# A change to a kernel

A Trainium2 kernel in raw Bass. Each change is traced through the code before it is run; then its result is given, and at the end why.

## The inputs

The reference program's inputs, by name, type and shape:

~~~text
x: float32 [4096, 128]
adj: float32 [4096, 4096]
L0_gnn_W1: float32 [128, 128]
L0_gnn_b1: float32 [128]
L0_gnn_W2: float32 [128, 128]
L0_gnn_b2: float32 [128]
L1_gnn_ff0_w: float32 [2, 128, 128]
L1_gnn_ff1_w: float32 [2, 128, 128]
L1_gnn_attn_w: float32 [2, 256]
L1_gnn_g1: float32 [128]
L1_gnn_b1: float32 [128]
L1_gnn_g2: float32 [128]
L1_gnn_b2: float32 [128]
~~~

## The kernel

This version passes the check below. Parts that the changes do not touch are left out, as marked.

~~~python
import math
from contextlib import ExitStack
import concourse.bass as bass
from concourse import mybir
F32 = mybir.dt.float32
BF16 = mybir.dt.bfloat16
U8 = mybir.dt.uint8
I32 = mybir.dt.int32
ALU = mybir.AluOpType
ACT = mybir.ActivationFunctionType
AX_X = mybir.AxisListType.X
P = 128
GW = 512
BPG = GW // P
WIDE = 1024
JB = 2
# ... lines 17 to 19 left out
LN_EPS = 1e-5
# ... lines 21 to 37 left out
def build(nc, t, out):
    N, C = t["adj"].shape[0], t["W1"].shape[0]
    K = (t["weights"].shape[1] - C - 6) // (3 * C + 2)
    B = N // P
    NG = N // GW
# ... lines 43 to 46 left out
    GB = WIDE // P
    NC = B // JB
# ... lines 49 to 52 left out
    s_dram = nc.dram_tensor("s_src", [K, N], F32).ap()
    ctx = ExitStack()
    with ctx:
        block_scope = ctx
        def sb(name, shape, dtype, scope=None):
            return (scope or block_scope).enter_context(nc.sbuf_tensor(name, shape, dtype))
        def sem(name):
            return block_scope.enter_context(nc.semaphore(name))
        W = sb("W", [P, 4, B, C], F32)
# ... lines 62 to 69 left out
        ident = sb("ident", [P, P], F32)
        ident_u8 = sb("ident_u8", [P, P], U8)
        wa = sb("wa", [P, K * 2], F32)
        wag = sb("wag", [P, K * 2], F32)
# ... lines 74 to 81 left out
        half = sb("half", [P, B], F32)
# ... lines 83 to 86 left out
        eps_all = sb("eps_all", [P, B], F32)
        g_mean = sb("g_mean", [P, K, C], F32)
        wag_mean = sb("wag_mean", [P, K * 2], F32)
        small = sb("small", [P, 16], F32)
# ... lines 91 to 96 stand in the diff
        span = sb("span", [P, 2 * K], F32)
        early_st = sb("early_st", [P, GB], F32)
        early_rows = sb("early_rows", [GB, P], F32)
        highest = sb("highest", [2 * K, 1], F32)
        top_diag = sb("top_diag", [2 * K, 2 * K], F32)
        Rrow = sb("Rrow", [P, 2, WIDE], F32)
# ... lines 103 to 132 left out
        x1 = W[:, X1, :, :]
        xT0 = W[:, Z0, :, :].rearrange("p b c -> p (b c)")
        colacc = xT0
        raw_sums = xT0
# ... lines 137 to 161 left out
        ps = ctx.enter_context(nc.psum_tensor("ps", [P, 8, GW], F32))
        def sems(names):
            return [sem(name) for name in names.split()]
        x_loaded = [sem(f"x_loaded{k}") for k in range(XP)]
        first_loaded, consts, skip_loaded, ident_ready, zeros_ready, skip_step, skip_ready = sems(
            "first_loaded consts skip_loaded ident_ready zeros_ready skip_step skip_ready")
        near_loaded = [sem(f"near_loaded{s}") for s in range(RING)]
        row_loaded = sems("row_loaded0 row_loaded1")
        half_loaded = sems("half_loaded0 half_loaded1")
        col_loaded = [sem(f"col_loaded{s}") for s in range(RING)]
        mask_stored = sems("mask_stored0 mask_stored1")
# ... lines 173 to 186 stand in the diff
            "first_capped first_row first_relu first_masked half_relu half_masked early_step early_ready early_turned early_copied early_stored")
        span_turned, top_step, top_done = sems("span_turned top_step top_done")
        mix_turned, mixT_ready, mix_done, mix_ready, z_done, z_read = sems(
            "mix_turned mixT_ready mix_done mix_ready z_done z_read")
        span_step, span_ready, npass_step, npass_ready = sems("span_step span_ready npass_step npass_ready")
        gref_step, below_ready, inside_step, exp_ready, weigh_step, yw_ready = sems(
            "gref_step below_ready inside_step exp_ready weigh_step yw_ready")
        row_in, row_capped, row_ready, relu_made, t_made, chunk_done = sems(
            "row_in row_capped row_ready relu_made t_made chunk_done")
        ref_step, drop_ready, factor_ready, kept = sems("ref_step drop_ready factor_ready kept")
        num_copied, fold_done, fold_read, inv_ready, att_made, squared, rs_step, rs_ready = sems(
            "num_copied fold_done fold_read inv_ready att_made squared rs_step rs_ready")
        y_scaled, y_ready, exp_y_ready, part_summed, sum_ready = sems(
            "y_scaled y_ready exp_y_ready part_summed sum_ready")
        fin_stats, fin_moments, fin_step, fin_scaled, fin_shifted, out_ready, stored = sems(
            "fin_stats fin_moments fin_step fin_scaled fin_shifted out_ready stored")
        act_gate, dve_gate, pool_gate, sp_gate = sems("act_gate dve_gate pool_gate sp_gate")
        half_done, tail_mixed, tail_stats, tail_moments, tail_step, tail_scaled, tail_shifted, tail_written, tail_ready = sems(
# ... lines 205 to 216 left out
        def group(k):
            return slice(k * BPG, (k + 1) * BPG)
        def cols(k, n=P):
            return slice(k * n, (k + 1) * n)
# ... lines 221 to 226 left out
        BANK_ORDER = list(range(1, NG)) + [0]
# ... lines 228 to 234 left out
        def near_groups(b):
            h = b // HB2
            return [range(h * NG // 2, (h + 1) * NG // 2), range((1 - h) * NG // 2, (2 - h) * NG // 2)]
        WEIGHTS_AT = B - RING
# ... lines 239 to 245 stand in the diff
        EARLY = 6
# ... lines 247 to 252 stand in the diff
            return colbuf[:, n - AHEAD, :], ROUNDS * RING + AHEAD + n - AHEAD
        def head_slice(tensor, h):
            return tensor[:, bass.ds(h, 1), :].rearrange("p o n -> p (o n)")
        def blocks_of(k, part=None):
            lo = k * GB + (0 if part is None else part * BPG)
            return slice(lo, lo + (GB if part is None else BPG))
        def half_of(part):
            return slice(part * BPG, (part + 1) * BPG)
# ... lines 261 to 265 left out
        PIECES = [slice(0, BPG), slice(BPG, BPG + 2), slice(BPG + 2, GB)]
# ... lines 267 to 271 left out
        def _(sp):
            for k in range(XP):
                sp.dma_start(xT0[:, cols(k, N // XP)], t["xT"][:, cols(k, N // XP)]).then_inc(x_loaded[k], 16)
            for b in range(B):
# ... lines 276 to 280 left out
                sp.wait_ge(pe_block, b + 1)
# ... lines 282 to 292 left out
            sp.dma_start(raw_sums, t["xT"]).then_inc(skip_loaded, 16)
            def reload(u, b, turn):
                sp.wait_ge(pe_block, turn + (1 + MASK_CREDIT))
                sp.wait_ge(mask_made, turn + (1 + MASK_CREDIT))
# ... lines 297 to 328 left out
            for n in range(LATE):
                turn = B - LATE + n
                sp.wait_ge(mask_made, turn + (1 + MASK_CREDIT))
                sp.dma_start(dram_block(mask_dram, late(n)[1]), mtile[:, turn % SN, :]).then_inc(mask_stored[turn % SN], 16)
            sp.wait_ge(early_stored, 16)
            source_row(0, 0)
            sp.wait_ge(agg_done, 2 * NG)
# ... lines 336 to 349 left out
            for n, own in enumerate(PIECES):
# ... lines 351 to 355 left out
        def _(pool):
            pool.memset(ident[:, :], 0.0).then_inc(ident_ready, 1)
            pool.memset(half[:, :], -0.5).then_inc(ident_ready, 1)
            pool.wait_ge(ident_ready, 2)
            pool.affine_select(out=ident[:, :], in_=ident[:, :], compare_op=ALU.not_equal, fill=1.0, base=0,
# ... lines 361 to 366 stand in the diff
            pool.memset(mixed[:, :, 2 * C:2 * C + 1], 1.0 / C).then_inc(consts_ready, 1)
            def spread_scale(b):
                pool.wait_ge(diag_ready, b + 1)
                pool.partition_all_reduce(dinv_row[:, cols(b)], diag[:, b % RING, :], P, bass.bass_isa.ReduceOp.add)\
                    .then_inc(dinv_ready, 1)
# ... lines 372 to 385 left out
            pool.partition_all_reduce(wag_mean[:, :], wag[:, :], P, bass.bass_isa.ReduceOp.add).then_inc(consts_ready, 1)
# ... lines 387 to 391 left out
            pool.wait_ge(dinv_ready, B)
            for k in range(NG):
                own = raw_sums[:, cols(k, GW)]
                pool.tensor_scalar(own, own, b2_col, None, ALU.add).then_inc(skip_step, 1)
                pool.wait_ge(skip_step, k + 1)
                pool.tensor_tensor(own, own, dinv_row[:, cols(k, GW)], ALU.mult).then_inc(skip_ready, 1)
            done = [0]
            def pstep(instruction):
                done[0] += 1
                instruction.then_inc(pool_step, 1)
                pool.wait_ge(pool_step, done[0])
# ... lines 403 to 420 stand in the diff
                pool.sem_inc(pool_gate, 1)
                pool.tensor_scalar(rs[:, half_of(part)], sumsq[:, half_of(part)], 1.0 / C, LN_EPS, ALU.mult, ALU.add)\
                    .then_inc(rs_step, 1)
                pool.wait_ge(rs_step, at_turn(u + 1))
                pool.tensor_tensor(rs[:, half_of(part)], rs[:, half_of(part)], half[:, 0:BPG], ALU.pow).then_inc(rs_ready, 1)
            def final_scale(f):
                pool.wait_ge(fin_moments, at_turn(f + 1))
                pool.sem_inc(pool_gate, 1)
                pool.tensor_scalar(fin_scale[:, :], fin_mv[:, :, 1], LN_EPS, 1.0, ALU.add, ALU.mult).then_inc(fin_step, 1)
                pool.wait_ge(fin_step, at_turn(f + 1))
                pool.tensor_tensor(fin_scale[:, :], fin_scale[:, :], half[:, 0:GB], ALU.pow).then_inc(fin_scaled, 1)
# ... lines 432 to 442 left out
            def tail_row_scale(n):
# ... lines 444 to 446 left out
                pool.tensor_scalar(rs[:, own], sumsq[:, own], 1.0 / C, LN_EPS, ALU.mult, ALU.add).then_inc(rs_step, 1)
                pool.wait_ge(rs_step, at_turn(last_phase * 2 + (n + 1)))
                pool.tensor_tensor(rs[:, own], rs[:, own], half[:, own], ALU.pow).then_inc(rs_ready, 1)
# ... lines 450 to 453 left out
            for n, own in enumerate(PIECES):
                pool.wait_ge(tail_moments, n + 1)
                pool.tensor_scalar(tail_scale[:, own], tail_mv[:, own, 1], LN_EPS, 1.0, ALU.add, ALU.mult).then_inc(tail_step, 1)
                pool.wait_ge(tail_step, n + 1)
                pool.tensor_tensor(tail_scale[:, own], tail_scale[:, own], half[:, own], ALU.pow).then_inc(tail_scaled, 1)
        @block.scalar
        def _(act):
# ... lines 461 to 465 left out
            for k in range(NG):
                act.wait_ge(xw_done, k + 1)
                act.activation(xw_g[:, group(k), :].rearrange("p b c -> p (b c)"), ps[:, k, :], ACT.Copy).then_inc(xw_ready, 1)
# ... lines 469 to 477 left out
            for k in range(NG):
                act.wait_ge(h_summed, k + 1)
                act.activation(hT[:, k % HB, :], hT[:, k % HB, :], ACT.Relu).then_inc(hT_ready, 1)
            act.wait_ge(weights_done, 1)
            for head in range(K):
                at = (1 - head) * C
                act.activation(mixed[:, head, at:at + C], ps[:, 0, cols(head)], ACT.Copy).then_inc(weights_read, 1)
            act.activation(wa[:, :], ps[:, 0, K * C:K * (C + 2)], ACT.Copy).then_inc(weights_read, 1)
            act.wait_ge(g_ready, NG)
            def supply(turn, u, b):
                act.wait_ge(pe_block, turn + (MASK_CREDIT - 1))
                act.activation(stat[:, u, :], block_of(xw_g, b), ACT.Copy).then_inc(g_copied, 1)
            def store_mask(turn, b, tile):
                act.wait_ge(mask_made, turn + (1 + MASK_CREDIT))
                act.dma_start(dram_block(mask_dram, b), mtile[:, tile, :]).then_inc(mask_stored[tile], 16)
            for turn, (u, b) in enumerate(FIRST_TURNS):
# ... lines 494 to 500 left out
            def read_z(r):
                act.wait_ge(z_done, r + 1)
                act.wait_ge(scale_ready, r // 2 + 1)
                for i in range(2):
                    b = 2 * r + i
                    last = act.activation(W[:, Z0:Z1 + 1:2, b, :],
# ... lines 507 to 516 stand in the diff
            read_z(1)
            act.wait_ge(mix_done, 1)
# ... lines 519 to 525 stand in the diff
                act.activation(s_rows[:, :], ps[0:K * B, 6, P:2 * P], ACT.Copy).then_inc(s_copied, 1)
                act.wait_ge(s_copied, 1)
                act.dma_start(s_dram.rearrange("k (b p) -> (k b) p", p=P)[GB:K * B, :], s_rows[GB:K * B, :]).then_inc(s_stored, 16)
            def turn_weights(q):
                if not isinstance(q, int):
                    act.wait_ge(relu_made, at_turn(q * (G * NC)))
                act.wait_ge(below_ready, at_turn(q + 1))
                act.activation(ratio[:, :], below[:, :], ACT.Exp, scale=1.0 - SLOPE)
                act.activation(weight[:, :], below[:, :], ACT.Exp, scale=SLOPE).then_inc(exp_ready, 1)
                act.wait_ge(exp_ready, at_turn(q + 1))
            def exp_row(ph, slot):
                act.wait_ge(row_capped, at_turn(ph + 1))
                act.activation(Rrow[:, slot, :], Rrow[:, slot, :], ACT.Exp, scale=1.0 - SLOPE).then_inc(row_ready, 1)
            def relus(q, g, c):
                at = q * (G * NC) + (g * NC + c)
                act.wait_ge(chunk_done, at_turn(at + 1))
                if c == 0:
                    act.wait_ge(row_ready, at_turn(q * G + (g + 1)))
                for j in range(JB):
                    last = act.activation(T[:, c % TS, j, :], Rrow[:, g % 2, :], ACT.Relu,
                                          scale=ratio[:, c * JB + j:c * JB + j + 1], bias=small[:, 8:9])
                last.then_inc(relu_made, 1)
            def exp_half_row(part):
                act.wait_ge(*((first_capped, 1) if part == 0 else (row_capped, 1)))
                own = Rrow[:, 0, cols(part, GW)]
                act.activation(own, own, ACT.Exp, scale=1.0 - SLOPE).then_inc(first_row if part == 0 else row_ready, 1)
            def relu_quarter(n):
                j, part = QUARTERS[n]
                act.wait_ge(first_row if part == 0 else row_ready, 1)
                act.activation(T[:, 0, j, cols(part, GW)], Rrow[:, 0, cols(part, GW)], ACT.Relu,
                               scale=ratio[:, j:j + 1], bias=small[:, 8:9])\
                    .then_inc(first_relu if n < len(QUARTERS) - 1 else relu_made, 1)
            def relu_halves(c):
                for j in range(JB):
                    act.activation(T[:, c % TS, j, :], Rrow[:, 0, :], ACT.Relu, scale=ratio[:, c * JB + j:c * JB + j + 1],
                                   bias=small[:, 8:9]).then_inc(half_relu if j == 0 else relu_made, 1)
# ... lines 562 to 596 left out
            def exp_y(m, h, part):
# ... lines 598 to 600 left out
                act.activation(mixed_half(part, h), mixed_half(part, 1 - h), ACT.Exp, scale=float(K),
                               bias=exp_shift[:, :]).then_inc(exp_y_ready, 1)
# ... lines 603 to 669 left out
            def tail_exp(n):
                act.wait_ge(y_ready, at_turn(last_phase * 2 + (n + 1)))
                act.sem_inc(act_gate, 1)
                act.activation(mix[:, PIECES[n], 1, :], mix[:, PIECES[n], 0, :], ACT.Exp, scale=float(K),
                               bias=exp_shift[:, :]).then_inc(exp_y_ready, 1)
# ... lines 675 to 686 left out
            for i in range(BPG):
                last = act.activation(tail_rows[:, i, :], W[:, Z0, (G - 1) * GB + i, :], ACT.Identity,
                                      scale=tail_scale[:, i:i + 1], bias=tail_shift[:, i:i + 1])
            last.then_inc(tail_written, 1)
        @block.vector
        def _(v):
# ... lines 693 to 709 left out
            for b in range(B):
# ... lines 711 to 745 left out
                v.reciprocal(small[:, 4:5], small[:, 3:4]).then_inc(deg_step, 1)
# ... lines 747 to 755 left out
                v.wait_ge(pe_block, b + 1)
# ... lines 757 to 759 left out
                v.tensor_tensor(own, own, ident[:, :], ALU.add)
                v.tensor_scalar(stat[:, u, :], xw_g[:, b, :], d, None, ALU.mult).then_inc(stat_ready, 1)
                v.reciprocal(dinv_all[:, b:b + 1], d).then_inc(deg_step, 1)
                v.wait_ge(deg_step, b * DS + 7)
                if b >= RING:
                    v.wait_ge(dinv_ready, b - RING + 1)
                v.tensor_scalar(diag[:, u, :], ident[:, :], dinv_all[:, b:b + 1], None, ALU.mult).then_inc(diag_ready, 1)
                if HB2 < b < B - 1:
                    add_rest(b)
# ... lines 769 to 775 stand in the diff
            v.wait_ge(mix_step, 3)
            v.tensor_scalar(gain_mix[:, :], ident[:, :], vec[:, 0:1], vec[:, 6:7], ALU.mult, ALU.add).then_inc(gain_mix_ready, 1)
            def add_first_bias(k):
                v.wait_ge(agg_done, k + 1)
                v.wait_ge(dinv_ready, (k + 1) * BPG)
                if k >= HB:
                    v.wait_ge(hw_done, k - HB + 1)
                v.scalar_tensor_tensor(out=hT[:, k % HB, :], in0=dinv_row[:, cols(k, GW)], scalar=b1_col, in1=ps[:, k, :],
                                       op0=ALU.mult, op1=ALU.add).then_inc(h_summed, 1)
            def scale_hidden(k):
                v.wait_ge(hw_done, k + 1)
                v.tensor_tensor(xw_g[:, group(k), :], ps[:, k, :].rearrange("p (b c) -> p b c", c=C),
                                bcast(d2_all[:, group(k)], C), ALU.mult).then_inc(g_ready, 1)
            for k in range(NG + SN):
# ... lines 790 to 802 left out
            for head in range(K):
                at = (1 - head) * C
                v.tensor_reduce(row_mean[:, head:head + 1], mixed[:, head, at:at + C], AX_X, ALU.add).then_inc(mix_step, 1)
# ... lines 806 to 808 left out
            for head in range(K):
                at = (1 - head) * C
                v.tensor_scalar(mixed[:, head, at:at + C], mixed[:, head, at:at + C], row_mean[:, head:head + 1], None,
                                ALU.subtract).then_inc(mix_step, 1)
            def add_self(block, b):
                own = block[:, bass.ds(b * P, P)]
                v.tensor_tensor(own, own, ident[:, :], ALU.add).then_inc(own_ready, 1)
            def make_mask(turn, block, b, tile, stored):
                v.wait_ge(mask_stored[tile], stored)
                v.tensor_scalar(mtile[:, tile, :], block, 0.0, None, ALU.is_gt).then_inc(tile_step, 1)
                v.wait_ge(tile_step, turn + 1)
                own = mtile[:, tile, bass.ds(b * P, P)]
                v.tensor_tensor(own, own, ident_u8[:, :], ALU.max).then_inc(mask_made, 1)
            for turn, (u, b) in enumerate(FIRST_TURNS):
                if turn >= RING:
                    v.wait_ge(row_loaded[u], ROWS_IN[u] + 16)
                    add_self(rowbuf[:, u, :], b)
# ... lines 826 to 832 stand in the diff
            with v.Fori(0, ROUNDS) as i:
                for u in range(RING):
                    v.wait_ge(col_loaded[u], i * 16 + 16 * (NI + 1))
# ... lines 836 to 851 left out
            def add_features(k):
                v.wait_ge(agg_done, NG + k + 1)
                v.wait_ge(skip_ready, k + 1)
                own = raw_sums[:, cols(k, GW)]
                v.tensor_tensor(own, ps[:, k, :], own, ALU.add).then_inc(raw_ready, 1)
# ... lines 857 to 914 stand in the diff
                    .then_inc(below_ready, 1)
            def set_inside(q, h, stage):
                if stage == 0:
                    v.tensor_scalar(inside[:, :], head_slice(st, 2 + h), gref[:, CUR:CUR + 1], None, ALU.is_le)\
                        .then_inc(inside_step, 1)
                else:
                    v.wait_ge(inside_step, at_turn(q * 2 + 1))
                    v.wait_ge(gref_step, at_turn(q * 2 + 2))
                    v.scalar_tensor_tensor(out=inside[:, :], in0=head_slice(st, 2 + h), scalar=gref[:, LO:LO + 1],
# ... lines 924 to 933 left out
            def mask_quarter(n):
# ... lines 935 to 937 left out
                own = T[:, 0, j, cols(part, GW)]
                v.scalar_tensor_tensor(out=own, in0=own, scalar=1.0, in1=mring[:, 0, j, cols(part, GW)],
                                       op0=ALU.add, op1=ALU.mult).then_inc(first_masked if n < len(QUARTERS) - 1 else t_made, 1)
            def mask_halves(c):
                v.wait_ge(mask_loaded[c % TS], 16)
                for j in range(JB):
# ... lines 944 to 946 left out
                                           op0=ALU.add, op1=ALU.mult).then_inc(half_masked if j == 0 else t_made, 1)
            def weigh_weights(q):
                v.wait_ge(exp_ready, at_turn(q + 1))
# ... lines 950 to 960 stand in the diff
                last.then_inc(yw_ready, 1)
            def mask(q, g, c):
                at = q * (G * NC) + (g * NC + c)
                v.wait_ge(mask_loaded[c % TS], at_turn(q * (G * NC // TS * 16) + (g * (NC // TS) + c // TS + 1) * 16))
                v.wait_ge(relu_made, at_turn(at + 1))
# ... lines 966 to 969 left out
            def cap_sources(h, g):
                s_src = st[:, bass.ds(h, 1), blocks_of(g)].rearrange("p o b -> p (o b)")
# ... lines 972 to 985 left out
            def reference(q, h, new_head, g, s):
                at = q * (G * 4) + (g * 4 + 2 * G - 4 * G)
# ... lines 988 to 990 left out
                if s == 1:
                    v.wait_ge(ref_step, at_turn(at + 1))
# ... lines 993 to 996 left out
                if s == 2:
                    v.wait_ge(ref_step, at_turn(at + 3))
                    v.wait_ge(factor_ready, at_turn(q * G + (g - G + 1)))
                    v.scalar_tensor_tensor(out=drop[:, :], in0=log_part[:, :], scalar=gref[:, CUR:CUR + 1], in1=own,
                                           op0=ALU.add, op1=ALU.subtract).then_inc(ref_step, 1)
                if s == 3:
                    v.wait_ge(ref_step, at_turn(at + 4))
# ... lines 1004 to 1096 left out
            v.tensor_scalar(top_diag[:, :], ident[0:2 * K, 0:2 * K], highest[:, :], None, ALU.mult).then_inc(top_step, 1)
            v.wait_ge(top_done, 1)
            v.tensor_copy(gref[:, CUR:CUR + 1], ps[:, 7, 0:1]).then_inc(gref_step, 1)
            v.wait_ge(gref_step, 1)
# ... lines 1101 to 1106 stand in the diff
            weigh(0, 0)
            for n in range(len(QUARTERS)):
                mask_quarter(n)
# ... lines 1110 to 1268 left out
        def _(pe):
            def multiply(*args, **kw):
                return pe.matmul(*args, skip_group_check=True, **kw)
            def zero_banks(start, stop, k):
                return multiply(ps[:, k, :], zeros[:, 0:P], zeros[:, :], start=start, stop=stop)
            def aggregate(u, blocks):
                for k in range(NG):
                    last = multiply(ps[:, k, :], stat[:, u, :], blocks[:, u, cols(k, GW)], start=False, stop=False)
                return last
            def times_w2(k):
                pe.wait_ge(hT_ready, k + 1)
                for ib in range(BPG):
                    last = multiply(ps[:, k, cols(ib)], hT[:, k % HB, cols(ib)], w2[:, :], start=True, stop=True)
                last.then_inc(hw_done, 1)
            pe.sem_inc(pe_block, COL_CREDIT)
            pe.sem_inc(chunk_done, TS)
            pe.wait_ge(first_loaded, 16)
            for k in range(NG):
                pe.wait_ge(x_loaded[k * XP // NG], 16)
# ... lines 1288 to 1294 stand in the diff
                zero_banks(True, False, k)
            def aggregate_halves(u, turn, b):
                for groups, landed in zip(near_groups(b), (near_loaded[u], col_loaded[u])):
                    pe.wait_ge(landed, turn * 16 + 16)
                    for k in groups:
                        last = multiply(ps[:, k, :], stat[:, u, :], colbuf[:, u, cols(k, GW)], start=False, stop=False)
                last.then_inc(pe_block, 1)
            for first_turn, end_turn in ((0, NI // 2), (NI // 2, NI - 1)):
                with pe.Fori(first_turn, end_turn) as i:
                    for u in range(RING):
                        pe.wait_ge(stat_ready, i * RING + (u + 1))
                        aggregate_halves(u, i, first_turn * RING)
            for u in range(RING):
                pe.wait_ge(stat_ready, (NI - 1) * RING + (u + 1))
# ... lines 1309 to 1314 left out
            for i in range(NG + SN):
                k = i
                if k < NG:
                    last = multiply(ps[:, k, :], stat[:, u, :], colbuf[:, u, cols(k, GW)], start=False, stop=k < NG - 1)
                    last.then_inc(agg_done if k < NG - 1 else pe_block, 1)
                if k == NG - 1:
                    multiply(ps[:, k, 0:2], zeros[:, 0:P], zeros[:, 0:2], start=False, stop=True).then_inc(agg_done, 1)
                if 0 <= i - SN < NG:
                    times_w2(i - SN)
            pe.wait_ge(g_ready, 1)
# ... lines 1325 to 1331 left out
            pe.wait_ge(g_ready, NG)
            for turn, (u, b) in enumerate(FIRST_TURNS):
# ... lines 1334 to 1341 left out
                last.then_inc(pe_block, 1)
            with pe.Fori(0, ROUNDS) as i:
                for u in range(RING):
                    pe.wait_ge(col_loaded[u], i * 16 + 16 * (NI + 1))
                    pe.wait_ge(own_ready, i * RING + (AHEAD + u + 1))
                    pe.wait_ge(g_copied, i * RING + (u + 1))
                    aggregate(u, colbuf).then_inc(pe_block, 1)
            def late_sums(k, some):
                for n in some:
# ... lines 1351 to 1356 left out
                        pe.wait_ge(own_ready, ROUNDS * RING + AHEAD + n + 1)
                    last = multiply(ps[:, k, :], xw_g[:, b, :], block[:, cols(k, GW)], start=False, stop=n == LATE - 1)
                if n == LATE - 1:
# ... lines 1360 to 1379 stand in the diff
                    last = multiply(ps[:, 2 + r % Z_BANKS, cols(i, 2 * C)], raw_sums[:, cols(2 * r + i)],
                                    gff[:, :, :].rearrange("p k c -> p (k c)"), start=True, stop=True)
                last.then_inc(z_done, 1)
# ... lines 1383 to 1385 left out
                late_sums(k, [LATE - 1])
            turn_sums(0)
            for k in range(2, NG):
# ... lines 1389 to 1400 stand in the diff
            pe.wait_ge(early_copied, 1)
            for head in range(K):
# ... lines 1403 to 1410 stand in the diff
            for head in range(K):
# ... lines 1412 to 1426 stand in the diff
                pe.wait_ge(t_made, at_turn(q * (G * NC) + (g * NC + c + TS + 1)))
                if g == 0:
                    pe.wait_ge(yw_ready, at_turn(q * NC + (c + 1)))
                if c == 0:
                    if not isinstance(q, int) or g >= 2:
# ... lines 1432 to 1436 left out
                for j in range(JB):
                    for part in range(2):
                        last = multiply(ps[:, (g % 2) * 2 + part, :], Yw[:, c * JB + j, :], T[:, c % TS, j, cols(part, GW)],
# ... lines 1440 to 1535 left out
~~~

## The check

Each version is built for the chip and then run in the instruction-level simulator with its race detector on. The run must end, and the outputs must be finite and agree with the reference within bounds. A version can fail by a data race, a semaphore race, a deadlock, NaN or inf, wrong values, a read of memory that it has not written, or a refusal by the build. The simulator fills memory that was never written with NaN and refuses most reads of bytes that still belong to an earlier tile. The race detector takes semaphore waits and drains, with what follows from them, as order. Queue order serves between TensorE's matmuls and transposes, except in the row-tile case below; on another engine it does not order a compute instruction's write after an earlier compute instruction's read, whatever the distance. It also counts as data races, when nothing orders them, two engines on one PSUM bank and 32-partition quadrant, reads included; two matmuls from different row tiles of one tiling mode into one bank and quadrant; and two Pool instructions in which different Q7 cores both read or both write the same 16 partitions, the cores being counted from each operand's start partition. A wait on an engine's compute instruction covers its earlier compute instructions. Most reads of SBUF or PSUM bytes last written under another tensor's name are refused, padding included.

## Change 1, to the kernel above

~~~diff
--- before.py
+++ after.py
@@ -91,6 +91,12 @@
         bn = sb("bn", [P, B, 6], F32)
         mv = sb("mv", [P, B, 2], F32)
         rstd = sb("rstd", [P, B], F32)
+        comb = sb("comb", [P, B], F32)
+        eps_both = sb("eps_both", [P, B], F32)
+        neg_mean = sb("neg_mean", [P, B], F32)
+        shift = sb("shift", [P, B], F32)
+        turner = sb("turner", [P, P + 2 * K], F32)
+        raw_st = sb("raw_st", [P, B, 2 * K], F32)
         r2 = sb("r2", [P, B], F32)
         st = sb("st", [P, 2 * K, B], F32)
         s_rows = sb("s_rows", [K * B, P], F32)
@@ -173,14 +179,14 @@
         mask_loaded = [sem(f"mask_loaded{s}") for s in range(TS)]
         xw_done, xw_ready, rowsum_done, deg_step, deg_ready, root_ready = sems(
             "xw_done xw_ready rowsum_done deg_step deg_ready root_ready")
-        stat_ready, diag_ready, dinv_ready, pe_block, agg_done, h_summed, hT_ready, hw_done, g_ready, g_copied, mask_made, tile_step = sems(
-            "stat_ready diag_ready dinv_ready pe_block agg_done h_summed hT_ready hw_done g_ready g_copied mask_made tile_step")
+        stat_ready, diag_ready, dinv_ready, moments_step, pe_block, agg_done, h_summed, hT_ready, hw_done, g_ready, g_copied, mask_made, tile_step = sems(
+            "stat_ready diag_ready dinv_ready moments_step pe_block agg_done h_summed hT_ready hw_done g_ready g_copied mask_made tile_step")
         own_ready, colown_done, colacc_done, colrow_ready, colpart_step = sems(
             "own_ready colown_done colacc_done colrow_ready colpart_step")
         weights_done, weights_read, gain_mix_ready, mix_step, products_ready, consts_ready, centred = sems(
             "weights_done weights_read gain_mix_ready mix_step products_ready consts_ready centred")
-        raw_ready, tr_done, rows_ready, stats_ready, moments_ready, scale_ready, r2_ready, pool_step = sems(
-            "raw_ready tr_done rows_ready stats_ready moments_ready scale_ready r2_ready pool_step")
+        raw_ready, tr_done, rows_ready, stats_ready, moments_ready, scale_ready, comb_ready, r2_step, r2_ready, pool_step, raw_st_ready = sems(
+            "raw_ready tr_done rows_ready stats_ready moments_ready scale_ready comb_ready r2_step r2_ready pool_step raw_st_ready")
         x1_ready, st_done, st_step, st_ready, s_turned, s_copied, s_stored = sems(
             "x1_ready st_done st_step st_ready s_turned s_copied s_stored")
         first_capped, first_row, first_relu, first_masked, half_relu, half_masked, early_step, early_ready, early_turned, early_copied, early_stored = sems(
@@ -239,7 +245,10 @@
         ROWS_IN = [16 * (B // 2)] * 2
         MAX_PASSES = 1 << 12
         ZR = B // 2
-        Z_FIRST, Z_BANKS, Z_WAITING = 4, 4, 8
+        Z_FIRST, Z_BANKS, Z_WAITING = 4, 3, 8
+        TW = P + 2 * K
+        WHOLE = 2
+        OWN_ST = GW - GB * 2 * K
         QUARTERS = [(j, part) for j in range(JB) for part in range(2)]
         HALVED = range(1, 3)
         PHASE = NC
@@ -247,6 +256,11 @@
         def more_passes(eng):
             eng.wait_ge(npass_ready, 1)
             return eng.value_load(npass[0:1, 0:1], min_val=0, max_val=MAX_PASSES)
+        def turned(b):
+            k, ib = b // BPG, b % BPG
+            if k < WHOLE:
+                return ps[:, k, cols(ib)]
+            return ps[:, k if ib < 2 else k - 2, ib % 2 * TW:ib % 2 * TW + P]
         def late(n):
             if n < AHEAD:
                 return rowbuf[:, n, :], ROUNDS * RING + AHEAD + RING + n
@@ -361,6 +375,7 @@
                                pattern=[[-1, P]], channel_multiplier=1).then_inc(ident_ready, 1)
             pool.wait_ge(ident_ready, 3)
             pool.tensor_copy(ident_u8[:, :], ident[:, :]).then_inc(ident_ready, 1)
+            pool.tensor_copy(turner[:, 0:P], ident[:, :]).then_inc(ident_ready, 1)
             pool.memset(ones[:, :], 1.0).then_inc(consts_ready, 1)
             pool.memset(keeps[:, 0:1], 1.0).then_inc(consts_ready, 1)
             pool.memset(keeps[:, 1:2], 0.0).then_inc(consts_ready, 1)
@@ -403,18 +418,20 @@
             def scale_rows(k):
                 pool.wait_ge(moments_ready, k + 1)
                 pstep(pool.tensor_tensor(rstd[:, group(k)], mv[:, group(k), 1], eps_all[:, group(k)], ALU.add))
-                pool.tensor_tensor(rstd[:, group(k)], rstd[:, group(k)], half[:, group(k)], ALU.pow).then_inc(scale_ready, 1)
-            def scale_again(k):
-                pool.wait_ge(scale_ready, k + 1)
+                pstep(pool.tensor_tensor(rstd[:, group(k)], rstd[:, group(k)], half[:, group(k)], ALU.pow))
+                pool.tensor_tensor(shift[:, group(k)], neg_mean[:, group(k)], rstd[:, group(k)], ALU.mult).then_inc(scale_ready, 1)
+            def scale_both(k):
+                pool.wait_ge(moments_ready, k + 1)
                 own = group(k)
-                r = r2[:, own]
-                pstep(pool.tensor_tensor(r, rstd[:, own], rstd[:, own], ALU.mult))
-                pstep(pool.tensor_tensor(r, r, mv[:, own, 1], ALU.mult))
-                pstep(pool.tensor_scalar(r, r, LN_EPS, 1.0, ALU.add, ALU.mult))
-                pool.tensor_tensor(r, r, half[:, own], ALU.pow).then_inc(r2_ready, 1)
-            for k in range(NG):
+                r = comb[:, own]
+                pstep(pool.tensor_scalar(r, mv[:, own, 1], 1.0 + LN_EPS, 0.0, ALU.mult, ALU.add))
+                pstep(pool.tensor_tensor(r, r, eps_both[:, own], ALU.add))
+                pool.tensor_tensor(r, r, half[:, own], ALU.pow).then_inc(comb_ready, 1)
+            for k in range(NG - 1):
                 scale_rows(k)
-                scale_again(k)
+                scale_both(k)
+            scale_both(NG - 1)
+            scale_rows(NG - 1)
             def row_scale(m, part):
                 u = m * 2 + part
                 pool.wait_ge(squared, at_turn(u + 1))
@@ -507,10 +524,33 @@
                                           ps[:, 2 + r % Z_BANKS, cols(i, 2 * C)].rearrange("p (h c) -> p h c", h=K),
                                           ACT.Copy, scale=rstd[:, b:b + 1])
                 last.then_inc(z_read, 1)
-            act.wait_ge(early_turned, 1)
-            act.activation(early_rows[:, :], ps[0:GB, 1, 0:P], ACT.Copy).then_inc(early_copied, 1)
-            act.wait_ge(early_copied, 1)
-            act.dma_start(s_dram[0, 0:WIDE].rearrange("(b p) -> b p", p=P), early_rows[:, :]).then_inc(early_stored, 16)
+            def copy_sources(k):
+                act.wait_ge(tr_done, k + 1)
+                if k >= WHOLE:
+                    for i, at in enumerate((k, k - 2)):
+                        last = act.activation(raw_st[:, k * BPG + 2 * i:k * BPG + 2 * i + 2, :],
+                                              ps[:, at, 0:2 * TW].rearrange("p (b n) -> p b n", n=TW)[:, :, P:TW], ACT.Copy)
+                    last.then_inc(raw_st_ready, 1)
+            def copy_first_sources():
+                act.wait_ge(st_done, WHOLE)
+                act.activation(raw_st[:, 0:GB, :], ps[:, 0, OWN_ST:GW].rearrange("p (b m) -> p b m", m=2 * K), ACT.Copy)\
+                    .then_inc(raw_st_ready, 1)
+            def normalise(k):
+                act.wait_ge(scale_ready, k + 1)
+                for b in range(k * BPG, (k + 1) * BPG):
+                    last = act.activation(x1[:, b, :], turned(b), ACT.Identity, scale=rstd[:, b:b + 1], bias=shift[:, b:b + 1])
+                last.then_inc(x1_ready, 1)
+            for k in range(NG - 1):
+                if k == EARLY - 1:
+                    act.wait_ge(early_turned, 1)
+                    act.activation(early_rows[:, :], ps[0:GB, 1, 0:P], ACT.Copy).then_inc(early_copied, 1)
+                    act.wait_ge(early_copied, 1)
+                    act.dma_start(s_dram[0, 0:WIDE].rearrange("(b p) -> b p", p=P), early_rows[:, :]).then_inc(early_stored, 16)
+                copy_sources(k)
+                if k == WHOLE + 1:
+                    copy_first_sources()
+                normalise(k)
+            copy_sources(NG - 1)
             act.wait_ge(mix_turned, 1)
             act.activation(mixT[:, :, :].rearrange("p k c -> p (k c)"), ps[:, 1, 0:K * C], ACT.Copy).then_inc(mixT_ready, 1)
             read_z(0)
@@ -519,7 +559,9 @@
             for head in range(K):
                 at = head * C
                 act.activation(mixed[:, head, at:at + C], ps[:, 1, cols(K + head)], ACT.Copy).then_inc(mix_ready, 1)
-            for r in range(2, Z_FIRST):
+            read_z(2)
+            normalise(NG - 1)
+            for r in range(3, Z_FIRST):
                 read_z(r)
             def store_sources():
                 act.wait_ge(s_turned, 1)
@@ -769,7 +811,9 @@
             v.tensor_tensor(d2_all[:, :], d_all[:, :], d_all[:, :], ALU.mult).then_inc(mix_step, 1)
             v.wait_ge(consts, 16)
             v.scalar_tensor_tensor(out=eps_all[:, :], in0=dinv_all[:, :], scalar=LN_EPS, in1=dinv_all[:, :],
-                                   op0=ALU.mult, op1=ALU.mult)
+                                   op0=ALU.mult, op1=ALU.mult).then_inc(r2_step, 1)
+            v.wait_ge(r2_step, 1)
+            v.tensor_scalar(eps_both[:, :], eps_all[:, :], LN_EPS, None, ALU.mult)
             v.tensor_tensor(vec[:, 6:7], vec[:, 1:2], vec[:, 0:1], ALU.subtract).then_inc(mix_step, 1)
             v.wait_ge(mix_step, 2)
             v.tensor_scalar(vec[:, 6:7], vec[:, 6:7], 1.0 / C, None, ALU.mult).then_inc(mix_step, 1)
@@ -826,7 +870,7 @@
                     v.wait_ge(own_ready, turn - RING + 1)
                 make_mask(turn, (rowbuf if turn >= RING else colbuf)[:, u, :], b, turn % SN, 16 * (turn // SN + 1))
             v.wait_ge(consts_ready, 8)
-            v.scalar_tensor_tensor(out=wag[:, :], in0=wag_mean[:, :], scalar=-1.0 / C, in1=wag[:, :],
+            v.scalar_tensor_tensor(out=turner[:, P:TW], in0=wag_mean[:, :], scalar=-1.0 / C, in1=wag[:, :],
                                    op0=ALU.mult, op1=ALU.add).then_inc(centred, 1)
             v.scalar_tensor_tensor(out=gff[:, :, :], in0=g_mean[:, :, :], scalar=-1.0 / C, in1=gff[:, :, :],
                                    op0=ALU.mult, op1=ALU.add).then_inc(centred, 1)
@@ -857,58 +901,45 @@
             def stats(k):
                 v.wait_ge(tr_done, k + 1)
                 for ib in range(BPG):
-                    last = v.bn_stats(bn[:, k * BPG + ib, :], ps[:, k, cols(ib)])
+                    last = v.bn_stats(bn[:, k * BPG + ib, :], turned(k * BPG + ib))
                 last.then_inc(stats_ready, 1)
             def moments(k):
                 v.wait_ge(stats_ready, k + 1)
                 for b in range(k * BPG, (k + 1) * BPG):
                     last = v.bn_aggr(mv[:, b, :], bn[:, b, :])
-                last.then_inc(moments_ready, 1)
-            def normalise(k):
-                v.wait_ge(scale_ready, k + 1)
-                for b in range(k * BPG, (k + 1) * BPG):
-                    last = v.tensor_scalar(x1[:, b, :], ps[:, k, cols(b % BPG)], mv[:, b, 0:1], rstd[:, b:b + 1],
-                                           ALU.subtract, ALU.mult)
-                last.then_inc(x1_ready, 1)
+                last.then_inc(moments_step, 1)
+                v.wait_ge(moments_step, k + 1)
+                v.tensor_scalar(neg_mean[:, group(k)], mv[:, group(k), 0], -1.0, None, ALU.mult).then_inc(moments_ready, 1)
             late_mask(0)
             add_features(0)
             for k in range(NG - 1):
                 stats(k)
                 moments(k)
-                if k >= 1:
-                    normalise(k - 1)
                 add_features(k + 1)
                 if k == EARLY - 3:
-                    v.wait_ge(st_done, 2)
-                    v.wait_ge(r2_ready, 2)
+                    v.wait_ge(raw_st_ready, 3)
+                    v.wait_ge(comb_ready, 2)
                     v.wait_ge(consts_ready, 8)
-                    v.tensor_tensor(early_st[:, :], ps[:, 0, 0:2 * K * GB].rearrange("p (b m) -> p m b", m=2 * K)[:, 0, :],
-                                    rstd[:, 0:GB], ALU.mult).then_inc(early_step, 1)
+                    v.tensor_tensor(early_st[:, :], raw_st[:, 0:GB, 0], comb[:, 0:GB], ALU.mult).then_inc(early_step, 1)
                     v.wait_ge(early_step, 1)
-                    v.tensor_tensor(early_st[:, :], early_st[:, :], r2[:, 0:GB], ALU.mult).then_inc(early_step, 1)
-                    v.wait_ge(early_step, 2)
                     v.tensor_scalar(early_st[:, :], early_st[:, :], s_const[:, 0:1], None, ALU.add).then_inc(early_ready, 1)
                 if k + 1 < LATE:
                     late_mask(k + 1)
             stats(NG - 1)
             moments(NG - 1)
-            normalise(NG - 2)
-            normalise(NG - 1)
-            v.wait_ge(st_done, NG)
-            v.wait_ge(scale_ready, NG)
-            v.tensor_tensor(st[:, :, :], ps[:, 0, 0:2 * K * B].rearrange("p (b m) -> p m b", m=2 * K),
-                            rstd[:, :].unsqueeze(1).broadcast_to([P, 2 * K, B]), ALU.mult).then_inc(st_step, 1)
+            v.wait_ge(raw_st_ready, NG - 1)
+            v.wait_ge(comb_ready, NG)
+            v.tensor_tensor(st[:, :, :], raw_st[:, :, :].rearrange("p b m -> p m b"),
+                            comb[:, :].unsqueeze(1).broadcast_to([P, 2 * K, B]), ALU.mult).then_inc(st_step, 1)
             v.wait_ge(st_step, 1)
-            v.wait_ge(r2_ready, NG)
-            v.tensor_tensor(st[:, :, :], st[:, :, :], r2[:, :].unsqueeze(1).broadcast_to([P, 2 * K, B]), ALU.mult)\
-                .then_inc(st_step, 1)
-            v.wait_ge(st_step, 2)
             v.tensor_tensor(st[:, :, :], st[:, :, :], bcast(s_const[:, :], B), ALU.add).then_inc(st_ready, 1)
             v.wait_ge(st_ready, 1)
             v.tensor_reduce(span[:, 0:K], st[:, K:2 * K, :], AX_X, ALU.max).then_inc(span_step, 1)
             v.tensor_reduce(span[:, K:2 * K], st[:, K:2 * K, :], AX_X, ALU.min).then_inc(span_step, 1)
             v.wait_ge(span_step, 2)
             v.tensor_scalar(span[:, K:2 * K], span[:, K:2 * K], -1.0, None, ALU.mult).then_inc(span_ready, 1)
+            v.wait_ge(scale_ready, NG)
+            v.reciprocal(r2[:, :], rstd[:, :]).then_inc(r2_step, 1)
             def set_window(q, h):
                 v.tensor_scalar(gref[:, LO:LO + 1], gref[:, CUR:CUR + 1], -WINDOW, None, ALU.add).then_inc(gref_step, 1)
                 v.tensor_scalar(below[:, :], head_slice(st, 2 + h), gref[:, CUR:CUR + 1], 0.0, ALU.subtract, ALU.min)\
@@ -950,11 +981,15 @@
                 v.wait_ge(inside_step, at_turn(q * 2 + 2))
                 v.tensor_tensor(weight[:, :], weight[:, :], inside[:, :], ALU.mult).then_inc(weigh_step, 1)
                 v.wait_ge(weigh_step, at_turn(q * 2 + 1))
+                if isinstance(q, int):
+                    v.wait_ge(r2_ready, 1)
                 v.tensor_tensor(r2w[:, :], weight[:, :], r2[:, :], ALU.mult).then_inc(weigh_step, 1)
                 v.wait_ge(weigh_step, at_turn(q * 2 + 2))
             def weigh(q, c):
                 if not isinstance(q, int):
                     v.wait_ge(chunk_done, at_turn(q * (G * NC) + (c + 1 + TS - NC)))
+                else:
+                    v.wait_ge(x1_ready, c * JB // BPG + 1)
                 for b in range(c * JB, (c + 1) * JB):
                     last = v.tensor_scalar(Yw[:, b, :], x1[:, b, :], r2w[:, b:b + 1], weight[:, b:b + 1],
                                            ALU.mult, ALU.add)
@@ -1101,6 +1136,8 @@
             set_window(0, 0)
             cap_half_row(0)
             cap_half_row(1)
+            v.wait_ge(r2_step, 2)
+            v.tensor_tensor(r2[:, :], r2[:, :], comb[:, :], ALU.mult).then_inc(r2_ready, 1)
             set_inside(0, 0, 0)
             set_inside(0, 0, 1)
             weigh_weights(0)
@@ -1288,7 +1325,7 @@
                 for b in range(k * BPG, (k + 1) * BPG):
                     last = multiply(ps[:, k, cols(b % BPG)], xT0[:, cols(b)], w1[:, :], start=True, stop=True)
                 last.then_inc(xw_done, 1)
-            pe.wait_ge(ident_ready, 4)
+            pe.wait_ge(ident_ready, 5)
             pe.wait_ge(zeros_ready, 3)
             for k in range(NG):
                 pe.wait_ge(xw_ready, k + 1)
@@ -1360,20 +1397,26 @@
                     last.then_inc(agg_done, 1)
             def turn_sums(k):
                 pe.wait_ge(raw_ready, k + 1)
+                if k >= WHOLE:
+                    pe.wait_ge(x1_ready, k - 1)
+                    pe.wait_ge(centred, 2)
                 for ib in range(BPG):
-                    last = pe.transpose(ps[:, k, cols(ib)], raw_sums[:, cols(k * BPG + ib)], ident[:, :])
+                    own = raw_sums[:, cols(k * BPG + ib)]
+                    if k < WHOLE:
+                        last = pe.transpose(ps[:, k, cols(ib)], own, ident[:, :])
+                    else:
+                        last = multiply(ps[:, k if ib < 2 else k - 2, cols(ib % 2, TW)], own, turner[:, :], start=True, stop=True)
                 last.then_inc(tr_done, 1)
             def sources(k):
-                pe.wait_ge(raw_ready, k + 1)
                 pe.wait_ge(x1_ready, 1)
-                pe.wait_ge(centred, 2)
                 for ib in range(BPG):
                     b = k * BPG + ib
-                    last = multiply(ps[:, 0, cols(b, 2 * K)], raw_sums[:, cols(b)], wag[:, :], start=True, stop=True)
+                    last = multiply(ps[:, 0, OWN_ST + b * 2 * K:OWN_ST + (b + 1) * 2 * K], raw_sums[:, cols(b)],
+                                    turner[:, P:TW], start=True, stop=True)
                 last.then_inc(st_done, 1)
             def multiply_z(r):
                 if r < Z_BANKS:
-                    pe.wait_ge(x1_ready, 2 + r + 1)
+                    pe.wait_ge(x1_ready, 4 + r + 1)
                 else:
                     pe.wait_ge(z_read, r - Z_BANKS + 1)
                 for i in range(2):
@@ -1389,12 +1432,11 @@
                 late_sums(k, range(LATE // 2))
                 turn_sums(k - 1)
                 late_sums(k, range(LATE // 2, LATE))
-                if k == EARLY - 1:
-                    pe.wait_ge(early_ready, 1)
-                if k >= 3:
+                if 3 <= k < 3 + WHOLE:
                     sources(k - 3)
                 if k == EARLY:
-                    pe.wait_ge(x1_ready, 2)
+                    pe.wait_ge(early_ready, 1)
+                    pe.wait_ge(x1_ready, 4)
                     pe.transpose(ps[0:GB, 1, 0:P], early_st[:, :], ident[:, :]).then_inc(early_turned, 1)
             turn_sums(NG - 1)
             pe.wait_ge(mix_step, 9)
@@ -1403,8 +1445,6 @@
                 at = (1 - head) * C
                 last = pe.transpose(ps[:, 1, cols(head)], mixed[:, head, at:at + C], ident[:, :])
             last.then_inc(mix_turned, 1)
-            for k in range(NG - 3, NG):
-                sources(k)
             multiply_z(0)
             multiply_z(1)
             pe.wait_ge(mixT_ready, 1)
@@ -1412,15 +1452,16 @@
                 last = multiply(ps[:, 1, cols(K + head)], mixT[:, head, :], gff[:, head, :], start=True, stop=True)
             last.then_inc(mix_done, 1)
             multiply_z(2)
+            multiply_z(3)
             pe.wait_ge(span_ready, 1)
             pe.wait_ge(x1_ready, NG - 1)
             pe.transpose(ps[0:2 * K, 6, 0:P], span[:, :], ident[:, :]).then_inc(span_turned, 1)
-            multiply_z(3)
+            multiply_z(4)
             pe.wait_ge(top_step, 2)
             pe.wait_ge(x1_ready, NG)
             multiply(ps[:, 7, 0:2 * K], ones[0:2 * K, :], top_diag[:, :], start=True, stop=True).then_inc(top_done, 1)
             pe.transpose(ps[0:K * B, 6, P:2 * P], st[:, 0:K, :].rearrange("p k b -> p (k b)"), ident[:, :]).then_inc(s_turned, 1)
-            for r in range(4, Z_WAITING):
+            for r in range(5, Z_WAITING):
                 multiply_z(r)
             pe.wait_ge(mix_ready, K)
             def chunk(q, g, c):
~~~

### Trace

1. Hunks in order.
 - New SBUF tensors: comb, eps_both, neg_mean, shift, turner [P, P+2K], raw_st [P, B, 2K].
 - New semaphores: moments_step, comb_ready, r2_step, raw_st_ready.
 - Z_BANKS goes 4 to 3. TW, WHOLE=2 and OWN_ST are added.
 - turned(b) maps a block to its PSUM place.
 - Pool copies ident into turner.
 - scale_rows also makes shift; scale_both makes comb.
 - ACT gains copy_sources, copy_first_sources and normalise, and the early copy moves into its loop. normalise(NG-1) goes between z reads.
 - Vector makes eps_both and puts the centred wag in turner. stats reads turned(b); moments makes neg_mean; normalise leaves this engine. early_st and st come from raw_st and comb, and r2 is a reciprocal times comb.
 - PE: ident_ready 5; turn_sums uses two banks for k >= 2; sources only for k = 0, 1; the z waits change.

2. Sizes. `ps` has 8 banks of GW=512. st rows use K*B partitions and top_diag uses 2K columns. The layout fits K=2, C=128, B=32, NG=8, GB=8. Then TW=132, two blocks take 264 columns, and OWN_ST = 512-32 = 480. sources(0) and sources(1) write columns 480 to 511 of bank 0. turner adds 528 bytes per partition and raw_st adds 512. The growth is small.

3. Does turner hold data before its first read? Pool writes 0:P after ident_ready 3 and makes the fifth increment; PE waits for 5. Vector writes P:TW with `centred`, and turn_sums waits `centred, 2` for k >= 2. sources(0) follows turn_sums(2) on PE, so that wait covers it too. These bytes are ready.

4. Pool arithmetic. eps_both is written by Vector long before moments_ready, whose wait covers the engine's earlier instructions. comb = (var*(1+eps) + eps*e)^-0.5 with e = eps*dinv². The old product rstd*r2 is (var + eps*(var+e))^-0.5, the same value. r2 = comb/rstd agrees. r2_step reaches 1, then 2 at the reciprocal, and the wait for 2 comes before the product. The values hold.

5. Slot reuse in PSUM. Group 2 goes to bank 2 (blocks 8, 9) and bank 0 (blocks 10, 11). turn_sums(2) waits x1_ready 1, so normalise(0) has left bank 0. Group 4 takes banks 4 and 2 and waits x1_ready 3. Group 7 takes banks 7 and 5 and waits x1_ready 6. Each older reader is finished, because stats(k) precedes scale_ready and hence x1_ready. The transposed data is not overwritten too early.

6. Z banks. Z 0 uses bank 2 after x1_ready 5 (group 4 used 4 and 2). Z 1 uses bank 3 after x1_ready 6. Z 2 uses bank 4 after x1_ready 7. Z 3 waits z_read 1. ACT's read_z(2) needs z_done 3, and PE reaches that after x1_ready 7, so normalise(7) standing behind it closes no cycle.

7. Can the early path hang? Vector at k=3 waits raw_st_ready 3. copy_sources(2) gives 1, copy_sources(3) gives 2 and copy_first_sources gives 3. They need tr_done 4 and st_done 2. PE provides those at its k=4, needing raw_ready 4 from Vector's k=2 and x1_ready 2. add_features(4) needs late_sums(4), which PE reaches before turn_sums(4). The early transpose at PE k=6 follows, and ACT waits for it at its k=5 after x1_ready 5, while PE needs 4. No cycle appears. The final wait on raw_st_ready is 7, and groups 2 to 7 plus the first sources give 7.

8. Do two engines now read one bank together? On Vector, stats(k) has `v.wait_ge(tr_done, k + 1)` and then `bn_stats(..., turned(...))`. On ACT, copy_sources(k) has `act.wait_ge(tr_done, k + 1)` and then reads `ps[:, at, 0:2 * TW]` for at = k and k-2. Take k=2: both wait tr_done 3. Vector reads bank 2 columns 0:128 and 132:260 and the same of bank 0. ACT reads columns 128:132 and 260:264 of bank 2, then of bank 0. All 128 partitions are used by both.

9. Is there an order between them? ACT's previous instruction is normalise(1), which waits scale_ready 2; that depends on moments(1), before stats(2). stats(2) waits only tr_done, and stats_ready is awaited by Vector alone. ACT's first instruction to depend on stats(2) is normalise(2), through scale_ready 3, and it comes after the copy. In the other direction Vector first waits on raw_st_ready at k=3, for 3. Neither read is ordered with the other. The Trainium skill's PSUM page says ScalarE and VectorE on the same bank and quadrant collide even when both read, at disjoint columns too. The same pair recurs for k = 3 to 7.

10. A second place: sources(0) on PE writes bank 0 columns 480 onward at PE k=3, after turn_sums(2). Its printed wait is only x1_ready 1. stats(2) and normalise(2) read bank 0 after tr_done 3 and nothing printed makes PE wait for them. The removed `raw_ready` wait would not have helped. Some lines of late_sums are left out, so a wait there cannot be seen, but it would not order step 8's pair. sources(1) is after stats(2) through raw_ready 4, yet x1_ready 2 leaves it free against normalise(2) on ACT. This is the same kind of conflict.

11. Ranking. No build refusal appears: the matmul outputs stay within one bank, ACT and Vector access PSUM legally, and Pool touches SBUF only. No deadlock or unwritten read was found, and values would agree. The unordered bank reads of step 8 are met at group 2, with step 10 close by. The forecast is a PSUM bank conflict reported as a data race.

Verdict before the run: it fails with a data race (chance of passing: 4 in 100).

### Result

The version failed with a data race.

~~~text
PsumBankConflict: PSUM bank conflict (core 0): DVE READ(ps) and the earlier PE WRITE(ps) both use PSUM bank 0, partitions 0-31, and nothing orders them: the earlier instruction is PE instruction #581 and engine DVE is only synchronized with PE instructions through #574.
Prior Instruction I-7200 :  PE Matmult out=[dt.float32@ps_set+492:[[4096, 128], [1, 4]]] in=[dt.float32@turner_set+128:[[132, 128], [1, 4]], dt.float32@W_set+384:[[16384, 128], [1, 128]]] start_tensor_calc=True stop_tensor_calc=True tile_size=(128, 128) tile_position=(0, 0)  update:S[st_done]++1
Current Instruction I-4553 : DVE BNStats out=[dt.float32@bn_set+60:[[192, 128], [1, 6]]] in=[dt.float32@ps_set:[[4096, 128], [1, 128]]] 
~~~

## Trying a fix

Step 10 found this pair: `ps`+492 is column 480+12, so Matmult #581 is sources(0), block 3; `bn`+60 is block 10 in stats(2). A repair needs both `sources` calls before turn_sums(2), whose `tr_done` covers them, and `copy_sources` waiting on `stats_ready` for step 8.

~~~diff
--- before.py
+++ after.py
@@ -526,5 +526,5 @@
                 last.then_inc(z_read, 1)
             def copy_sources(k):
-                act.wait_ge(tr_done, k + 1)
+                act.wait_ge(stats_ready, k + 1)
                 if k >= WHOLE:
                     for i, at in enumerate((k, k - 2)):
@@ -1410,4 +1410,5 @@
             def sources(k):
                 pe.wait_ge(x1_ready, 1)
+                pe.wait_ge(centred, 2)
                 for ib in range(BPG):
                     b = k * BPG + ib
@@ -1431,8 +1432,9 @@
             for k in range(2, NG):
                 late_sums(k, range(LATE // 2))
+                if k == WHOLE + 1:
+                    for first in range(WHOLE):
+                        sources(first)
                 turn_sums(k - 1)
                 late_sums(k, range(LATE // 2, LATE))
-                if 3 <= k < 3 + WHOLE:
-                    sources(k - 3)
                 if k == EARLY:
                     pe.wait_ge(early_ready, 1)
~~~

Every reader of group 2 in bank 0 now follows `tr_done` 3 and hence both `sources` calls, and ACT's copies follow Vector's statistics. The added waits depend only on earlier work, so no new cycle appears. The main risk is hidden behind this fault: with three Z banks multiply_z(7) needs `z_read` 5, one more than Z_FIRST, and ACT's read of Z 4 lies in left-out lines. A pass is somewhat likelier than not. Chance of passing: 66 in 100.

The patched version passed the check.

The run confirms that the patched version is free of reported conflicts and of a deadlock at multiply_z(7); it was not run on a chip. It cures the fault by real order. Step 8's pair was never reported, so the `stats_ready` hunk is not proven alone. It gives up the overlap of ACT's copies with Vector's statistics of the same group. For k = 0 and 1 that wait guards no copy, and `normalise` waits longer anyway. The move of `sources` was a choice and not a need: a wait for `x1_ready` 3 in `sources` at its old place would also order step 10's pairs, since `normalise(2)` follows `copy_sources(2)` and, through `scale_ready` 3, `stats(2)`.

## Why change 1 failed

The rule, in the message and the Trainium skill's PSUM page, is bank and 32-partition quadrant, disjoint columns included. Before the change, `stats(k)` read `ps[:, k, ...]`, so only group 0 was in bank 0 and `x1_ready` 1 covered its readers. The page reports `PSUM_COLLISION` and wrong reads on silicon, so on a chip the read could return wrong data and raise that error when the two overlap; this version was not run there.

The trace in hindsight. Step 10 decided it. Step 11 put step 8's ACT and Vector reads first, while the run stopped on step 10's pair. Step 8's pair is a second hazard by the printed waits, though no run names it; the patched version closes it with `act.wait_ge(stats_ready, k + 1)`. Step 10's other conflict, `sources(1)` against `normalise(2)`, is gone too, since both `sources` calls now precede group 2 on PE. The message bears out step 2's assumed sizes: `turner` rows of 132, and 480 as the base of the source columns. It also shows that no left-out wait, which step 10 had allowed for, ordered its first pair.

To carry over. When a change places a tile's blocks in a PSUM bank that already has another user, list every reader and writer of that bank on each engine and find the order between each pair on two engines that share a 32-partition quadrant, even where the columns are disjoint or both accesses are reads.
